# A change to a kernel

A Trainium2 kernel in Tile for eight cores. Each change is traced through the code before it is run; then its result is given, and at the end why.

## The inputs

From the reference program:

~~~python
kernel_name = 'mk_recurrent_d2_jaxref_r8_7eacc9'
~~~

The reference program's inputs, by name, type and shape, before any split over the cores:

~~~text
L0_attn_x: bfloat16 [4, 512, 128]
L0_attn_Wq: bfloat16 [128, 128]
L0_attn_Wk: bfloat16 [128, 128]
L0_attn_Wv: bfloat16 [128, 128]
L0_attn_Wo: bfloat16 [128, 128]
L0_attn_bo: bfloat16 [128]
L0_attn_wk_comp: bfloat16 [16]
L0_attn_wv_comp: bfloat16 [16]
L0_attn_pe: bfloat16 [16, 128]
L0_attn_Wg: bfloat16 [128, 3]
L0_attn_bg: bfloat16 [3]
L0_ffn_W1: bfloat16 [8, 128, 512]
L0_ffn_b1: bfloat16 [8, 512]
L0_ffn_W2: bfloat16 [8, 512, 128]
L0_ffn_b2: bfloat16 [8, 128]
L0_ffn_Wr: bfloat16 [128, 8]
L0_ffn_br: bfloat16 [8]
L1_attn_ln_w: bfloat16 [128]
L1_attn_ln_b: bfloat16 [128]
L1_attn_W_qkv: bfloat16 [128, 384]
L1_attn_b_qkv: bfloat16 [384]
L1_attn_W_proj: bfloat16 [128, 128]
L1_attn_b_proj: bfloat16 [128]
L1_ffn_gate_w: bfloat16 [128, 8]
L1_ffn_gate_b: bfloat16 [8]
L1_ffn_w1: bfloat16 [8, 128, 512]
L1_ffn_b1: bfloat16 [8, 512]
L1_ffn_w2: bfloat16 [8, 512, 128]
L1_ffn_b2: bfloat16 [8, 128]
~~~

## The kernel

This version passes the check below. Parts that the changes do not touch are left out, as marked.

~~~python
import functools
import ml_dtypes
import numpy as np
import concourse.bass as bass
import concourse.tile as tile
from concourse import mybir
from concourse.libnrt import (
    PhysicalAddress,
    get_dma_mask_from_physical,
    logical_to_physical_core_id,
)
F32 = mybir.dt.float32
BF = mybir.dt.bfloat16
# ... lines 14 to 16 left out
AX = mybir.AxisListType
BIG = 1.0e30
# ... lines 19 to 24 stand in the diff
    return np.ascontiguousarray(a.astype(ml_dtypes.bfloat16))
@functools.cache
def _tables():
# ... lines 28 to 78 stand in the diff
    return arm.logical % 8, phys
def _target(arm, rank):
    me, phys = _ranks(arm)
    pa = PhysicalAddress.from_phys(phys[rank], node_id=arm.node_id_4)
    return dict(
        pid=pa.pnc,
        routing_id=pa.rid,
        dma_engine_mask=get_dma_mask_from_physical(int(arm) % 128, phys[rank]),
    )
def kernel(tc, ins, outs):
# ... lines 89 to 105 stand in the diff
            return sb.tile(list(shape), dt, name=f"{name or 't'}_{cnt[0]}")
# ... lines 107 to 112 stand in the diff
        def mm(o, l, r, start, stop, chk=False):
# ... lines 114 to 231 stand in the diff
            bt = T([128, 1], F32, name + "b")
            v.memset(bt[:], bias)
            sc.activation(l[:], var, AF.Ln, scale=scale, bias=bt[:])
            r = T([128, rows], F32, name)
            sc.activation(r[:], l[:], AF.Exp, scale=sgn)
            return r, l
        W3s = T([128, 256], BF, "W3s")
        w3p = W3[:, 0:256].rearrange("p (a two) -> p a two", two=2)
# ... lines 240 to 250 stand in the diff
        v.tensor_copy(RT[:, :, 64:72], wblk[:, 1, :].unsqueeze(1).to_broadcast([128, 4, 8]))
        v.tensor_tensor(
            RT[:, :, 0:64].rearrange("p t (f b) -> p t f b", f=8),
            trig.unsqueeze(3).to_broadcast([128, 4, 8, 8]),
# ... lines 255 to 283 stand in the diff
        v.tensor_copy(glg[:], lgp[:, :, 0:3])
        m8 = T([128, 2, 8], F32, "m8")
# ... lines 286 to 288 left out
        v.tensor_tensor(rmask[:], sr[:], m8[:, :, 1:2].to_broadcast([128, 2, 8]), ALU.is_ge)
        rd = T([128, 2, 8], F32, "rd")
        v.tensor_tensor(rd[:], sr[:], m8[:, :, 0:1].to_broadcast([128, 2, 8]), ALU.subtract)
        rex = T([128, 2, 8], F32, "rex")
        sc.activation(rex[:], rd[:], AF.Exp)
        v.tensor_tensor(rex[:], rex[:], rmask[:], ALU.mult)
# ... lines 295 to 313 stand in the diff
                xnT[:, 256:512].unsqueeze(1).to_broadcast([128, 2, 256]),
                ALU.mult,
            )
        y0 = ACC([128, 2, 128])
        hT = T([128, 8, 4, 256], BF, "hT0")
        w1, w2 = W1s[0], W2s[0]
# ... lines 320 to 329 stand in the diff
                    mm(hp[:, k, :], b1v[:, e, :, c], rwT[:], False, True)
                sc.activation(hT[:, e, 2 * c2 : 2 * c2 + 2, :], hp[:], AF.Relu)
        def ffn0_down(e):
            for c in range(4):
                for t in range(2):
                    mm(
                        y0[:, t, :],
                        hT[:, e, c, 128 * t : 128 * t + 128],
                        w2[:, e, c, :],
                        False,
                        e == 7 and c == 3,
                    )
# ... lines 342 to 351 left out
        kT = T([128, 512], BF, "kT")
        v.tensor_tensor(kT[:], qk_s[:, 0, :], qk_s[:, 1, :], ALU.add)
        q12 = T([128, 2, 256], BF, "q12")
        v.tensor_tensor(q12[:, 0, :], qp[:, 0, :], Ct[:, 256:512], ALU.mult)
        v.tensor_tensor(q12[:, 1, :], qp[:, 1, :], St[:, 256:512], ALU.mult)
        qT = T([128, 256], BF, "qT")
        v.tensor_tensor(qT[:], q12[:, 0, :], q12[:, 1, :], ALU.add)
        qbd = T([128, 8, 4, 32], BF, "qbd")
        v.tensor_tensor(
            qbd[:],
            qT[:].rearrange("p (j q) -> p j q", j=8).unsqueeze(2).to_broadcast([128, 8, 4, 32]),
            hm.unsqueeze(1).unsqueeze(3).to_broadcast([128, 8, 4, 32]),
# ... lines 364 to 373 stand in the diff
            G[:],
# ... lines 375 to 382 stand in the diff
        mm(Up[:], W3[:, 128:256], G[:, 0:4, :, :], True, False)
        mm(Up[:], W3s[:, 128:256], G[:, 4:8, :, :], False, True)
        Uq = PS([128, 4])
        mm(Uq[:], W3[:, 0:128], Gqs[:, 0:4], True, False)
        mm(Uq[:], W3s[:, 0:128], Gqs[:, 4:8], False, True)
        Um = T([128, 4, 32], F32, "Um")
        v.tensor_tensor(Um[:], Up[:], fm.unsqueeze(2).to_broadcast([128, 4, 32]), ALU.mult)
        Uqm = T([128, 4], F32, "Uqm")
        v.tensor_tensor(Uqm[:], Uq[:], fm, ALU.mult)
        ckf = T([128, 32], F32, "ckf")
        v.reduce_sum(ckf[:], Um[:].rearrange("p f n -> p n f"), axis=AX.X)
# ... lines 394 to 397 left out
        kcs = T([128, 48], BF, "kcs")
        v.tensor_scalar(kcs[:, 0:32], ckf[:], pecs[:], None, ALU.add)
        impp = PS([128, 32])
        mm(impp[:], qsb[:].to_broadcast([128, 128]), kcs[:, 0:32], True, True)
# ... lines 402 to 404 left out
        v.max(im8[:], imps[:])
        ix8 = T([128, 8], U32, "ix8")
# ... lines 407 to 440 stand in the diff
                j = 4 * hh + k
                mm(vp[:, k, :], xnT[:, 224 + 32 * j : 288 + 32 * j], W3[:, 256:384], True, True)
            sc.activation(
                Vw[:, 4 * hh : 4 * hh + 4, :, 0:8],
                vp[:].rearrange("p j (h d) -> p j h d", h=16),
# ... lines 446 to 456 stand in the diff
        v.reduce_max(gmx[:], glg[:], axis=AX.X)
        v.tensor_tensor(glg[:], glg[:], gmx[:].unsqueeze(2).to_broadcast([128, 2, 3]), ALU.subtract)
        gex = T([128, 2, 3], F32, "gex")
        sc.activation(gex[:], glg[:], AF.Exp)
        gsm = T([128, 2], F32, "gsm")
        v.reduce_sum(gsm[:], gex[:], axis=AX.X)
        v.reciprocal(gsm[:], gsm[:])
        gat = T([128, 2, 3], F32, "gat")
        v.tensor_tensor(gat[:], gex[:], gsm[:].unsqueeze(2).to_broadcast([128, 2, 3]), ALU.mult)
        oT = T([128, 256], BF, "oT")
        PTs = []
        def l0_rows(t):
            R = T([128, 4, 4, 7], F32, "R")
            for i in range(4):
                P = slice(32 * i, 32 * i + 32)
                rp = PS([128, 4, 112])
                mm(rp[:], rep[P, :], msk2[P, 4 * t : 4 * t + 4, :], True, False)
                for k in range(4):
                    j = 4 * t + k
                    qa = qbd[P, j].rearrange("p c q -> p (c q)")
                    mm(rp[:, k, 0:64], qa, kT[P, 224 + 32 * j : 288 + 32 * j], False, False)
                    mm(rp[:, k, 64:112], qa, kcs[P, :], False, k == 3)
                v.tensor_reduce(
                    R[:, i, :, :], rp[:].rearrange("p j (s k) -> p j s k", k=16), AX.X, ALU.max
                )
            M3 = T([128, 4, 4, 3], F32, "M3")
            v.tensor_reduce(M3[:, :, :, 0:1], R[:, :, :, 0:4], AX.X, ALU.max)
            v.tensor_reduce(M3[:, :, :, 1:2], R[:, :, :, 4:6], AX.X, ALU.max)
            v.tensor_copy(M3[:, :, :, 2:3], R[:, :, :, 6:7])
            v.tensor_scalar(
                negm0[t][:, :, 0:12],
                M3[:].rearrange("p i j s -> p i (j s)"),
                -0.1 * BIG,
                -1.0,
                ALU.max,
                ALU.mult,
            )
            nTp = PS([128, 128], BF)
            te.transpose(nTp[:], negm0[t][:].rearrange("p i r -> p (i r)"), ident)
            nT = T([128, 128], BF, "nT")
            v.tensor_copy(nT[:], nTp[:])
            return nT
        def l0_exp(t, nT):
# ... lines 500 to 506 stand in the diff
                    mm(tp[:, k, :], msk2[P, j, :], rep[P, :], k == 0, False)
                    mm(tp[:, k, :], Aseg[P, k, :], nT[P, :], False, False)
                    mm(tp[0:64, k, :], kT[P, 224 + 32 * j : 288 + 32 * j], qa, False, False)
                    mm(tp[64:112, k, :], kcs[P, :], qa, False, k == 3)
                sc.activation(
                    PT[:, i, :, :, :],
                    tp[:].rearrange("p j (c q) -> p j c q", c=4),
                    AF.Exp,
                    scale=SCALE,
# ... lines 516 to 522 stand in the diff
                    h = 4 * i + c
                    for k in range(4):
                        j = 4 * t + k
                        Q = slice(32 * k, 32 * k + 32)
                        te.matmul(
                            ow[Q, h, :], PT[0:64, i, k, c, :], Vw[:, j, h, :], start=True, stop=True,
                            skip_group_check=True, tile_position=(0, 32 * k),
                        )
                        te.matmul(
                            ocs[Q, h, :], PT[64:112, i, k, c, :], Vcs[64:112, h, :], start=True, stop=True,
# ... lines 533 to 546 left out
            v.tensor_tensor(
                o3[:, 2], ow[:, :, 0:8], den[:, 2].unsqueeze(2).to_broadcast([128, 16, 8]), ALU.mult
# ... lines 549 to 551 left out
            v.tensor_tensor(o01[:], fl[:, 0], fl[:, 1], ALU.add)
            v.tensor_tensor(o01[:], o01[:], fl[:, 2], ALU.add)
            oTp = PS([128, 128], BF)
            te.transpose(oTp[:], o01[:], ident)
# ... lines 556 to 562 stand in the diff
            yc = T([128, 2, 128], F32, name + "y")
            v.tensor_scalar(yc[:], src, -40.0, None, ALU.max)
            sc.activation(e1[:], yc[:], AF.Exp, scale=-1.0)
            sc.activation(e1[:], e1[:], AF.Ln, bias=1.0)
            sc.activation(e1[:], e1[:], AF.Exp, scale=-1.0)
# ... lines 568 to 591 stand in the diff
            v.bn_stats(st6[:], x1[:, t, :])
            v.bn_aggr(mv1[:, t, :], st6[:])
        rs, lrs = rsqrt(mv1[:, :, 1], 2, scale=1.0 + EPS, bias=EPS * EPS, name="rs1")
        rstd1, _ = rsqrt(mv1[:, :, 1], 2, name="rstd1")
        irs = T([128, 2], F32, "irs")
        sc.activation(irs[:], lrs[:], AF.Exp, scale=0.5)
        ir2 = T([128, 2], F32, "ir2")
        v.tensor_tensor(ir2[:], irs[:], rstd1[:], ALU.mult)
# ... lines 600 to 610 left out
        for arm in tc.SwitchCoreId([mybir.EngineType.Pool], n=256):
            me, _ = _ranks(arm)
            cc.remote_dma(zoth[:], zT[:], remote_sem=cc.sems[0], **_target(arm, me ^ 1))
            cc.wait_inc(cc.sems[0], 16, acquire=[zoth[:]])
# ... lines 615 to 617 left out
        v.tensor_scalar(Wl[:], Wqkv[:], lnw32[:], None, ALU.mult)
        bcp = PS([128, 2])
        for k in range(2):
            mm(bcp[:, k : k + 1], Wqkv[:, 128 * k : 128 * k + 128], lnwb[:, 1:2], True, True)
        bcol = T([128, 2], F32, "bcol")
# ... lines 623 to 630 stand in the diff
        lg = T([128, 2, 8], F32, "lg")
        for t in range(2):
            v.scalar_tensor_tensor(lg[:, t, :], lp[:, t, :], ir2[:, t : t + 1], gb[:], ALU.mult, ALU.add)
# ... lines 634 to 639 left out
        v.tensor_tensor(ld[:], lg[:], n8[:, :, 0:1].to_broadcast([128, 2, 8]), ALU.subtract)
# ... lines 641 to 658 left out
        v.tensor_tensor(
            oh[:],
            iota8.unsqueeze(1).to_broadcast([128, 2, 8]),
            dif[:].unsqueeze(2).to_broadcast([128, 2, 8]),
            ALU.is_equal,
        )
        v.tensor_copy(wpad[:, :, 32:40], oh[:])
        v.tensor_tensor(lsum[:], lsum[:], ir2[:], ALU.mult)
        v.tensor_tensor(lex[:], lex[:], oh[:], ALU.mult)
# ... lines 668 to 679 stand in the diff
        v.tensor_scalar(q1[:], qp1[:], bcol[:, 0:1], None, ALU.add)
        qb1 = T([128, 4, 256], BF, "qb1")
        v.tensor_tensor(
            qb1[:],
            q1[:].unsqueeze(1).to_broadcast([128, 4, 256]),
            hm.unsqueeze(2).to_broadcast([128, 4, 256]),
# ... lines 686 to 709 stand in the diff
                zT[:].unsqueeze(1).to_broadcast([128, 2, 256]),
                ALU.mult,
# ... lines 712 to 738 stand in the diff
                        hT1[:, c, 128 * t : 128 * t + 128],
                        w2[:, 4 * eh : 4 * eh + 4, c, :],
# ... lines 741 to 743 left out
                v.tensor_tensor(
                    ys[:, t, 4 * eh : 4 * eh + 4, :],
                    yp[:],
                    oh[:, t, 4 * eh : 4 * eh + 4].unsqueeze(2).to_broadcast([128, 4, 128]),
# ... lines 748 to 793 stand in the diff
            v.tensor_tensor(
                on[:].rearrange("p (h d) -> p h d", h=16),
                o[:, :, 0:8],
                rc[:].unsqueeze(2).to_broadcast([128, 16, 8]),
                ALU.mult,
            )
            oTp = PS([128, 128], BF)
            te.transpose(oTp[:], on[:], ident)
            oT1 = T([128, 128], BF, "oT1")
# ... lines 803 to 823 stand in the diff
~~~

## The check

Each version is built for the chip and then run in the instruction-level simulator with its race detector on. The run must end, and the outputs must be finite and agree with the reference within bounds. A version can fail by a data race, a semaphore race, a deadlock, NaN or inf, wrong values, a read of memory that it has not written, or a refusal by the build. The simulator fills memory that was never written with NaN and refuses most reads of bytes that still belong to an earlier tile. Tile gives a tile its slot at its first write; tiles of one tag take their slots in the order in which the code first writes them, while other ready work may be reordered; a deadlock over slots is found when the kernel is built. The race detector takes semaphore waits and drains, with what follows from them, as order. Queue order serves between TensorE's matmuls and transposes, except in the row-tile case below; on another engine it does not order a compute instruction's write after an earlier compute instruction's read, whatever the distance. It also counts as data races, when nothing orders them, two engines on one PSUM bank and 32-partition quadrant, reads included; two matmuls from different row tiles of one tiling mode into one bank and quadrant; and two Pool instructions in which different Q7 cores both read or both write the same 16 partitions, the cores being counted from each operand's start partition. A wait on an engine's compute instruction covers its earlier compute instructions. Most reads of SBUF or PSUM bytes last written under another tensor's name are refused, padding included.

## Change 1, to the kernel above

~~~diff
--- before.py
+++ after.py
@@ -19,6 +19,7 @@
 SCALE = float(1.0 / np.sqrt(8.0))
 EPS = 1e-5
 GROUPS = [list(range(8))]
+ACT_SET = 6
 def input_shard_spec():
     return {"L0_attn_x": (("core_a", "core_b"), None, None)}
 def _bf(a):
@@ -28,51 +29,52 @@
     inv = 1.0 / 10000.0 ** (np.arange(4, dtype=np.float32) * 2.0 / 8)
     d = np.arange(128)
     f_of_d = (d % 8) // 2
-    cs, trig, mask, stab = [], [], [], []
+    cs, mask, stab = [], [], []
     for half in range(2):
         pos = np.concatenate([(1 - half) * 256 + np.arange(256), half * 256 + np.arange(256)])
         ang = pos[:, None].astype(np.float32) * inv[None, :]
         C, S = np.cos(ang), np.sin(ang)
         cs.append(np.concatenate([C.T[f_of_d], S.T[f_of_d]], axis=1))
-        tg = np.concatenate([C, S], axis=1).reshape(4, 128, 8).transpose(1, 0, 2)
-        trig.append(tg.reshape(128, 32))
         r = np.arange(32)[:, None]
-        mk = np.zeros((32, 8, 112), np.float32)
+        mk = np.zeros((32, 8, 96), np.float32)
         kk = np.arange(64)[None, :]
-        n = np.arange(32)
-        act = np.where(n < 16, (1 - half) * 16 + n, half * 16 + n - 16)[None, :]
+        n = np.arange(32)[None, :]
         for j in range(8):
             ok = (kk <= r + 32) & (kk > r)
             if half == 0 and j == 0:
                 ok = ok & (kk >= 32)
-            mk[:, j, 0:64] = np.where(ok, 0.0, -BIG)
+            mk[:, j, 0:64] = ~ok
             s = half * 256 + 32 * j + r
-            mk[:, j, 64:96] = np.where((act + 1) * 16 <= s, 0.0, -BIG)
-        mask.append(np.tile(mk.reshape(32, 896), (4, 1)))
-        st = half * 256 + 32 * np.arange(8)[None, :] + (np.arange(128) % 32)[:, None]
-        stab.append(np.concatenate([st, np.full((128, 1), 16.0 * half)], axis=1))
-    half_bf = np.stack([np.concatenate([cs[h], trig[h], mask[h]], axis=1) for h in range(2)])
-    half_f32 = np.stack(stab).astype(np.float32)
+            mk[:, j, 64:96] = (n + 1) * 16 > s
+        mask.append(np.tile(mk.reshape(32, 768), (4, 1)))
+        stab.append(half * 256 + 32 * np.arange(8)[None, :] + (d % 32)[:, None])
+    ang = np.arange(512)[:, None].astype(np.float32) * inv[None, :]
+    trig = np.concatenate([np.cos(ang), np.sin(ang)], axis=1).reshape(4, 128, 8).transpose(1, 0, 2)
     ident = np.eye(128, dtype=np.float32)
     rep = np.zeros((128, 128), np.float32)
     for i in range(4):
         for c in range(4):
-            rep[32 * i + np.arange(32), 32 * c + np.arange(32)] = 1
+            rep[32 * i + np.arange(32), 32 * c + np.arange(32)] = -BIG
     A = np.zeros((128, 4, 112), np.float32)
     for i in range(4):
         for j in range(4):
             A[32 * i + 3 * j + 0, j, 0:64] = 1
             A[32 * i + 3 * j + 1, j, 64:96] = 1
             A[32 * i + 3 * j + 2, j, 96:112] = 1
-    hm = (((d % 32) // 8)[:, None] == np.arange(4)[None, :]).astype(np.float32)
-    fm = (f_of_d[:, None] == np.arange(4)[None, :]).astype(np.float32)
+    c4 = np.arange(4)[None, :]
+    hm = (((d % 32) // 8)[:, None] == c4).astype(np.float32)
+    em = ((d % 32)[:, None] == (8 * c4 + 8) % 32).astype(np.float32)
+    fm = (f_of_d[:, None] == c4).astype(np.float32)
     ind = ((d // 16)[:, None] == np.arange(8)[None, :]).astype(np.float32)
-    com_bf = np.concatenate([ident, rep, A.reshape(128, 448), hm, fm, ind], axis=1)
+    ind16 = (d[:, None] == (d % 16)[None, :]).astype(np.float32)
+    com_a = np.concatenate([ident, ind16, hm, fm, ind, trig.reshape(128, 32)], axis=1)
+    com_b = np.concatenate([rep, A.reshape(128, 448)], axis=1)
     cneg = np.tile((-1e-30 * (np.arange(8) + 1))[None, :], (128, 1))
     iota8 = np.tile(np.arange(8)[None, :], (128, 1))
     kk16 = np.tile((np.arange(16) % 8)[None, :], (128, 1))
-    com_f32 = np.concatenate([cneg, iota8, kk16], axis=1).astype(np.float32)
-    return _bf(half_bf), half_f32, _bf(com_bf), com_f32
+    com_f32 = np.concatenate([cneg, iota8, kk16, hm, em, ident[:, 0:8]], axis=1)
+    half_f32 = np.stack([np.concatenate([com_f32, t], axis=1) for t in stab]).astype(np.float32)
+    return _bf(np.stack(cs)), _bf(np.stack(mask)), half_f32, _bf(com_a), _bf(com_b)
 def _ranks(arm):
     base = arm.logical - arm.logical % 8
     phys = [logical_to_physical_core_id(base + q, arm.node_id_4, trn_type="TRN2") for q in range(8)]
@@ -89,17 +91,19 @@
     nc = tc.nc
     out = outs[0]
     v, sc, g, te = nc.vector, nc.scalar, nc.gpsimd, nc.tensor
-    half_bf_np, half_f32_np, com_bf_np, com_f32_np = _tables()
-    t_half_bf = nc.inline_tensor(half_bf_np, name="t_half_bf")
+    cs_np, mask_np, half_f32_np, com_a_np, com_b_np = _tables()
+    t_cs = nc.inline_tensor(cs_np, name="t_cs")
+    t_mask = nc.inline_tensor(mask_np, name="t_mask")
     t_half_f32 = nc.inline_tensor(half_f32_np, name="t_half_f32")
-    t_com_bf = nc.inline_tensor(com_bf_np, name="t_com_bf")
-    t_com_f32 = nc.inline_tensor(com_f32_np, name="t_com_f32")
+    t_com_a = nc.inline_tensor(com_a_np, name="t_com_a")
+    t_com_b = nc.inline_tensor(com_b_np, name="t_com_b")
     pid = nc.partition_id()
     half = pid % 2
     sb_cm = tc.sbuf_pool(name="sb", bufs=1)
-    ps_cm = tc.psum_pool(name="ps", bufs=6)
+    ps_cm = tc.psum_pool(name="ps", bufs=4)
+    f_cm = tc.psum_pool(name="pf", bufs=2)
     acc_cm = tc.psum_pool(name="acc", bufs=2)
-    with sb_cm as sb, ps_cm as psp, acc_cm as accp:
+    with sb_cm as sb, ps_cm as psp, f_cm as fp, acc_cm as accp:
         cnt = [0]
         def T(shape, dt=BF, name=None):
             cnt[0] += 1
@@ -107,6 +111,9 @@
         def PS(shape, dt=F32):
             cnt[0] += 1
             return psp.tile(list(shape), dt, name=f"ps_{cnt[0]}", tag="ps")
+        def PF(shape, dt=F32):
+            cnt[0] += 1
+            return fp.tile(list(shape), dt, name=f"pf_{cnt[0]}", tag="pf")
         def ACC(shape, dt=F32):
             cnt[0] += 1
             return accp.tile(list(shape), dt, name=f"acc_{cnt[0]}", tag="acc")
@@ -114,118 +121,137 @@
             return te.matmul(o, l, r, start=start, stop=stop, skip_group_check=not chk)
         x_in = ins["L0_attn_x"]
         xr = T([128, 4, 128], BF, "x")
-        nc.sync.dma_start(
-            out=xr[:, 2:4, :],
-            in_=x_in[0, bass.ds(half * 256, 256), :].rearrange("(t p) d -> p t d", p=128),
-        )
-        nc.sync.dma_start(
-            out=xr[:, 0:2, :],
-            in_=x_in[0, bass.ds((1 - half) * 256, 256), :].rearrange("(t p) d -> p t d", p=128),
-        )
-        com = T([128, 720], BF, "com")
-        sc.dma_start(out=com[:], in_=t_com_bf[:, :])
+        nc.sync.dma_start(out=xr[:], in_=x_in[0, :, :].rearrange("(t p) d -> p t d", p=128))
+        com = T([128, 304], BF, "com")
+        sc.dma_start(out=com[:], in_=t_com_a[:, :])
+        sc.add_instruction(
+            mybir.InstLoadActFuncSet(
+                name=nc.get_next_instruction_name(), act_func_set_id=ACT_SET, ins=[], outs=[]
+            )
+        )
         ident = com[:, 0:128]
-        rep = com[:, 128:256]
-        Aseg = com[:, 256:704].rearrange("p (j k) -> p j k", j=4)
-        hm = com[:, 704:708]
-        fm = com[:, 708:712]
-        ind = com[:, 712:720]
+        ind16 = com[:, 128:256]
+        hm = com[:, 256:260]
+        fm = com[:, 260:264]
+        ind = com[:, 264:272]
+        trig = com[:, 272:304].rearrange("p (t f) -> p t f", t=4)
         W3 = T([128, 384], BF, "W3")
-        sc.dma_start(out=W3[:, 0:128], in_=ins["L0_attn_Wq"][:, :])
-        sc.dma_start(out=W3[:, 128:256], in_=ins["L0_attn_Wk"][:, :])
+        nc.sync.dma_start(out=W3[:, 128:256], in_=ins["L0_attn_Wk"][:, :])
+        nc.sync.dma_start(out=W3[:, 0:128], in_=ins["L0_attn_Wq"][:, :])
+        cst = T([128, 1024], BF, "cst")
+        nc.sync.dma_start(out=cst[:], in_=t_cs[bass.ds(half, 1), :, :].squeeze(0))
+        Ct, St = cst[:, 0:512], cst[:, 512:1024]
+        hf = T([128, 56], F32, "hf")
+        nc.sync.dma_start(out=hf[:], in_=t_half_f32[bass.ds(half, 1), :, :].squeeze(0))
+        cneg, iota8, kk16 = hf[:, 0:8], hf[:, 8:16], hf[:, 16:32]
+        hm32, em32, id8, spos = hf[:, 32:36], hf[:, 36:40], hf[:, 40:48], hf[:, 48:56]
         sc.dma_start(out=W3[:, 256:384], in_=ins["L0_attn_Wv"][:, :])
-        hb = T([128, 1952], BF, "hb")
-        nc.sync.dma_start(out=hb[:], in_=t_half_bf[bass.ds(half, 1), :, :].squeeze(0))
-        Ct = hb[:, 0:512]
-        St = hb[:, 512:1024]
-        trig = hb[:, 1024:1056].rearrange("p (t f) -> p t f", t=4)
-        mask = hb[:, 1056:1952].rearrange("p (j k) -> p j k", j=8)
-        hf = T([128, 9], F32, "hf")
-        nc.sync.dma_start(out=hf[:], in_=t_half_f32[bass.ds(half, 1), :, :].squeeze(0))
-        cf = T([128, 32], F32, "cf")
-        nc.sync.dma_start(out=cf[:], in_=t_com_f32[:, :])
-        cneg, iota8, kk16 = cf[:, 0:8], cf[:, 8:16], cf[:, 16:32]
+        W1s, W2s = [], []
+        for L in range(2):
+            W1s.append(T([128, 8, 512], BF, f"w1_{L}"))
+            W2s.append(T([128, 8, 4, 128], BF, f"w2_{L}"))
+        def load_w(L, n1, n2):
+            for hh in range(2):
+                es = slice(4 * hh, 4 * hh + 4)
+                nc.sync.dma_start(out=W1s[L][:, es, :], in_=ins[n1][es, :, :].rearrange("e p h -> p e h"))
+            for hh in range(2):
+                es = slice(4 * hh, 4 * hh + 4)
+                nc.sync.dma_start(
+                    out=W2s[L][:, es, :, :], in_=ins[n2][es, :, :].rearrange("e (p c) d -> p e c d", c=4)
+                )
+        wkv = T([128, 2], BF, "wkv")
+        v.memset(wkv[:], 0.0)
+        pe = T([128, 128], BF, "pe")
+        v.memset(pe[:], 0.0)
+        rowb = T([128, 400], BF, "rowb")
+        v.memset(rowb[:], 0.0)
+        g.dma_start(out=wkv[0:16, 0:1], in_=ins["L0_attn_wk_comp"][:].unsqueeze(1))
+        g.dma_start(out=wkv[0:16, 1:2], in_=ins["L0_attn_wv_comp"][:].unsqueeze(1))
         Wgr = T([128, 11], BF, "Wgr")
         g.dma_start(out=Wgr[:, 0:3], in_=ins["L0_attn_Wg"][:, :])
         g.dma_start(out=Wgr[:, 3:11], in_=ins["L0_ffn_Wr"][:, :])
-        bgr = T([1, 11], BF, "bgr")
-        g.dma_start(out=bgr[:, 0:3], in_=ins["L0_attn_bg"][:].unsqueeze(0))
-        g.dma_start(out=bgr[:, 3:11], in_=ins["L0_ffn_br"][:].unsqueeze(0))
-        wcol = T([128, 2], BF, "wcol")
-        for k, nme in enumerate(("L0_attn_wk_comp", "L0_attn_wv_comp")):
-            for r in range(8):
-                g.dma_start(out=wcol[16 * r : 16 * r + 16, k : k + 1], in_=ins[nme][:].unsqueeze(1))
-        pe = T([16, 128], BF, "pe")
-        g.dma_start(out=pe[:], in_=ins["L0_attn_pe"][:, :])
-        W1s, W2s = [], []
-        for L, n1, n2 in ((0, "L0_ffn_W1", "L0_ffn_W2"), (1, "L1_ffn_w1", "L1_ffn_w2")):
-            w1 = T([128, 8, 512], BF, f"w1_{L}")
-            w2 = T([128, 8, 4, 128], BF, f"w2_{L}")
-            for hh in range(2):
-                es = slice(4 * hh, 4 * hh + 4)
-                nc.sync.dma_start(out=w1[:, es, :], in_=ins[n1][es, :, :].rearrange("e p h -> p e h"))
-            for hh in range(2):
-                es = slice(4 * hh, 4 * hh + 4)
-                nc.sync.dma_start(
-                    out=w2[:, es, :, :], in_=ins[n2][es, :, :].rearrange("e (p c) d -> p e c d", c=4)
-                )
-            W1s.append(w1)
-            W2s.append(w2)
+        g.dma_start(out=rowb[0:1, 0:3], in_=ins["L0_attn_bg"][:].unsqueeze(0))
+        g.dma_start(out=rowb[0:1, 3:11], in_=ins["L0_ffn_br"][:].unsqueeze(0))
+        g.dma_start(out=pe[0:16, :], in_=ins["L0_attn_pe"][:, :])
+        comb = T([128, 576], BF, "comb")
+        nc.sync.dma_start(out=comb[:], in_=t_com_b[:, :])
+        rep = comb[:, 0:128]
+        Aseg = comb[:, 128:576].rearrange("p (j k) -> p j k", j=4)
+        msk2 = T([128, 8, 112], BF, "msk2")
+        nc.sync.dma_start(
+            out=msk2[:, :, 0:96],
+            in_=t_mask[bass.ds(half, 1), :, :].squeeze(0).rearrange("p (j k) -> p j k", j=8),
+        )
+        load_w(0, "L0_ffn_W1", "L0_ffn_W2")
+        b1pad = T([128, 512], BF, "b1pad")
+        g.memset(b1pad[:], 0.0)
+        b2pad = T([128, 128], BF, "b2pad")
+        g.memset(b2pad[:], 0.0)
+        g.dma_start(out=b1pad[0:8, :], in_=ins["L0_ffn_b1"][:, :])
+        g.dma_start(out=b2pad[0:8, :], in_=ins["L0_ffn_b2"][:, :])
+        g.dma_start(out=rowb[0:1, 16:144], in_=ins["L0_attn_bo"][:].unsqueeze(0))
         Wo = T([128, 128], BF, "Wo")
-        sc.dma_start(out=Wo[:], in_=ins["L0_attn_Wo"][:, :])
-        bo = T([1, 128], BF, "bo")
-        g.dma_start(out=bo[:], in_=ins["L0_attn_bo"][:].unsqueeze(0))
-        b1bd = T([8, 8, 512], BF, "b1bd")
-        v.memset(b1bd[:], 0.0)
+        nc.sync.dma_start(out=Wo[:], in_=ins["L0_attn_Wo"][:, :])
+        xo = T([128, 2, 128], BF, "xo")
+        nc.sync.dma_start(
+            out=xo[:],
+            in_=x_in[0, bass.ds(half * 256, 256), :].rearrange("(t p) d -> p t d", p=128),
+        )
+        b1bd = T([128, 8, 512], BF, "b1bd")
         for e in range(8):
-            g.dma_start(out=b1bd[e : e + 1, e, :], in_=ins["L0_ffn_b1"][e : e + 1, :])
-        b2_0 = T([8, 128], BF, "b2_0")
-        g.dma_start(out=b2_0[:], in_=ins["L0_ffn_b2"][:, :])
+            g.tensor_scalar(b1bd[:, e, :], b1pad[:], id8[:, e : e + 1], None, ALU.mult)
+        Wqkv = T([128, 384], BF, "Wqkv")
+        nc.sync.dma_start(out=Wqkv[:], in_=ins["L1_attn_W_qkv"][:, :])
+        load_w(1, "L1_ffn_w1", "L1_ffn_w2")
+        Wp = T([128, 128], BF, "Wp")
+        nc.sync.dma_start(out=Wp[:], in_=ins["L1_attn_W_proj"][:, :])
         lnwb = T([128, 2], BF, "lnwb")
         g.dma_start(out=lnwb[:, 0:1], in_=ins["L1_attn_ln_w"][:].unsqueeze(1))
         g.dma_start(out=lnwb[:, 1:2], in_=ins["L1_attn_ln_b"][:].unsqueeze(1))
-        Wqkv = T([128, 384], BF, "Wqkv")
-        sc.dma_start(out=Wqkv[:], in_=ins["L1_attn_W_qkv"][:, :])
         bqk = T([128, 2], BF, "bqk")
-        g.dma_start(out=bqk[:, 0:1], in_=ins["L1_attn_b_qkv"][0:128].unsqueeze(1))
-        g.dma_start(out=bqk[:, 1:2], in_=ins["L1_attn_b_qkv"][128:256].unsqueeze(1))
+        g.dma_start(out=bqk[:], in_=ins["L1_attn_b_qkv"][0:256].rearrange("(k p) -> p k", p=128))
         bv = T([1, 128], BF, "bv")
         g.dma_start(out=bv[:], in_=ins["L1_attn_b_qkv"][256:384].unsqueeze(0))
-        Wp = T([128, 128], BF, "Wp")
-        sc.dma_start(out=Wp[:], in_=ins["L1_attn_W_proj"][:, :])
-        bp = T([1, 128], BF, "bp")
-        g.dma_start(out=bp[:], in_=ins["L1_attn_b_proj"][:].unsqueeze(0))
         gw = T([128, 8], BF, "gw")
         g.dma_start(out=gw[:], in_=ins["L1_ffn_gate_w"][:, :])
         gb = T([128, 8], BF, "gb")
         g.dma_start(out=gb[:], in_=ins["L1_ffn_gate_b"][:].partition_broadcast(128))
-        b1_1 = T([8, 512], BF, "b1_1")
-        g.dma_start(out=b1_1[:], in_=ins["L1_ffn_b1"][:, :])
-        b2_1 = T([8, 128], BF, "b2_1")
-        g.dma_start(out=b2_1[:], in_=ins["L1_ffn_b2"][:, :])
-        ones = T([128, 128], BF, "ones")
-        v.memset(ones[:], 1.0)
+        b1o = T([128, 512], BF, "b1o")
+        g.memset(b1o[:], 0.0)
+        b2o = T([128, 128], BF, "b2o")
+        g.memset(b2o[:], 0.0)
+        g.dma_start(out=b1o[32:40, :], in_=ins["L1_ffn_b1"][:, :])
+        g.dma_start(out=b2o[32:40, :], in_=ins["L1_ffn_b2"][:, :])
+        g.dma_start(out=rowb[0:1, 144:272], in_=ins["L1_attn_b_proj"][:].unsqueeze(0))
+        onerow = ident[:, 0:1].to_broadcast([128, 128])
+        rwp = T([128, 2, 128], BF, "rwp")
+        v.memset(rwp[:], 0.0)
+        xcs = T([128, 128], BF, "xcs")
+        v.memset(xcs[:], 0.0)
+        wvp = T([128, 128], BF, "wvp")
+        v.memset(wvp[:], 0.0)
         Vw = T([64, 8, 16, 9], BF, "Vw")
-        g.memset(Vw[:], 1.0)
+        v.memset(Vw[:], 1.0)
         Vcs = T([128, 16, 18], BF, "Vcs")
-        g.memset(Vcs[:], 0.0)
-        g.memset(Vcs[64:96, :, 8:9], 1.0)
-        g.memset(Vcs[96:128, :, 17:18], 1.0)
+        v.memset(Vcs[:], 0.0)
+        v.memset(Vcs[64:96, :, 8:9], 1.0)
+        v.memset(Vcs[96:128, :, 17:18], 1.0)
+        negm0 = [T([128, 4, 32], BF, "negm0") for _ in range(2)]
+        for t in range(2):
+            v.memset(negm0[t][:], 0.0)
         V1 = T([128, 4, 16, 9], BF, "V1")
         g.memset(V1[:], 1.0)
-        negm0 = [T([128, 4, 32], BF, "negm0") for _ in range(2)]
-        negm1 = [[T([128, 4, 32], BF, "negm1") for _ in range(4)] for _ in range(2)]
-        for t in range(2):
-            g.memset(negm0[t][:], 0.0)
-            for c in range(4):
-                g.memset(negm1[t][c][:], 0.0)
-        wpad = T([128, 2, 64], BF, "wpad")
+        negm1 = T([128, 2, 4, 4, 32], BF, "negm1")
+        g.memset(negm1[:], 0.0)
+        wpad = T([128, 2, 128], BF, "wpad")
         g.memset(wpad[:], 0.0)
-        every = T([128, 7, 2, 128], BF, "every")
-        g.memset(every[:], 0.0)
+        every = [T([128, 7, 128], BF, "every") for _ in range(2)]
+        for t in range(2):
+            g.memset(every[t][:], 0.0)
         zoth = T([128, 256], BF, "zoth")
-        g.memset(zoth[:], 0.0)
-        cc_cm = tc.collective(replica_groups=GROUPS, shared_outs=[zoth[:], every[:]], sems=2)
+        cc_cm = tc.collective(
+            replica_groups=GROUPS, shared_outs=[zoth[:], every[0][:], every[1][:]], sems=3
+        )
         cc = cc_cm.__enter__()
         def rsqrt(var, rows, scale=1.0, bias=EPS, sgn=-0.5, name="rs"):
             l = T([128, rows], F32, name + "l")
@@ -240,11 +266,15 @@
         w3sp = W3s[:].rearrange("p (a two) -> p a two", two=2)
         v.tensor_scalar(w3sp[:, :, 0], w3p[:, :, 1], -1.0, None, ALU.mult)
         v.tensor_copy(w3sp[:, :, 1], w3p[:, :, 0])
+        wcx = PS([128, 2])
+        mm(wcx[:], ind16, wkv[:], True, True)
+        pec = PS([128, 1])
+        mm(pec[:], pe[:], wkv[:, 0:1], True, True)
         wblk = T([128, 2, 8], F32, "wblk")
         v.tensor_tensor(
             wblk[:],
             ind.unsqueeze(1).to_broadcast([128, 2, 8]),
-            wcol[:].unsqueeze(2).to_broadcast([128, 2, 8]),
+            wcx[:].unsqueeze(2).to_broadcast([128, 2, 8]),
             ALU.mult,
         )
         RT = T([128, 4, 72], BF, "RT")
@@ -255,29 +285,28 @@
             wblk[:, 0, :].unsqueeze(1).unsqueeze(1).to_broadcast([128, 4, 8, 8]),
             ALU.mult,
         )
-        pec = PS([128, 1])
-        mm(pec[:], pe[:], wcol[0:16, 0:1], True, True)
         pecs = T([128, 1], F32, "pecs")
         v.tensor_copy(pecs[:], pec[:])
+        v.tensor_copy(wvp[0:16, 64:96], wkv[0:16, 1:2].to_broadcast([16, 32]))
         mv = T([128, 4, 2], F32, "mv")
         xn = T([128, 4, 128], BF, "xn")
-        for t in (2, 3, 0, 1):
+        for t in range(4):
             st6 = T([128, 6], F32, "st6")
             v.bn_stats(st6[:], xr[:, t, :])
             v.bn_aggr(mv[:, t, :], st6[:])
         rstd, _ = rsqrt(mv[:, :, 1], 4, name="rstd0")
-        for t in (2, 3, 0, 1):
+        for t in range(4):
             v.tensor_scalar(xn[:, t, :], xr[:, t, :], mv[:, t, 0:1], rstd[:, t : t + 1], ALU.subtract, ALU.mult)
         xTp = PS([128, 512], BF)
-        for t in (2, 3, 0, 1):
+        for t in range(4):
             te.transpose(xTp[:, 128 * t : 128 * t + 128], xn[:, t, :], ident)
         xnT = T([128, 512], BF, "xnT")
-        v.tensor_copy(xnT[:, 256:512], xTp[:, 256:512])
-        v.tensor_copy(xnT[:, 0:256], xTp[:, 0:256])
+        v.tensor_copy(xnT[:, 256:512], xTp[:, bass.ds(half * 256, 256)])
+        v.tensor_copy(xnT[:, 0:256], xTp[:, bass.ds((1 - half) * 256, 256)])
         lgp = PS([128, 2, 11])
         for t in range(2):
             mm(lgp[:, t, :], xnT[:, 256 + 128 * t : 384 + 128 * t], Wgr[:], True, False)
-            mm(lgp[:, t, :], ones[0:1, :], bgr[:], False, True)
+            mm(lgp[:, t, :], onerow, rowb[:, 0:11], False, True)
         sr = T([128, 2, 8], F32, "sr")
         v.tensor_tensor(sr[:], lgp[:, :, 3:11], cneg.unsqueeze(1).to_broadcast([128, 2, 8]), ALU.max)
         glg = T([128, 2, 3], F32, "glg")
@@ -295,19 +324,18 @@
         rsum = T([128, 2], F32, "rsum")
         v.reduce_sum(rsum[:], rex[:], axis=AX.X)
         v.reciprocal(rsum[:], rsum[:])
-        rw = T([128, 2, 8], BF, "rw")
-        v.tensor_tensor(rw[:], rex[:], rsum[:].unsqueeze(2).to_broadcast([128, 2, 8]), ALU.mult)
-        rwTp = PS([8, 256], BF)
-        for t in range(2):
-            te.transpose(rwTp[:, 128 * t : 128 * t + 128], rw[:, t, :], ident)
-        rwT = T([8, 256], BF, "rwT")
+        v.tensor_tensor(rwp[:, :, 0:8], rex[:], rsum[:].unsqueeze(2).to_broadcast([128, 2, 8]), ALU.mult)
+        rwTp = PS([128, 256], BF)
+        for t in range(2):
+            te.transpose(rwTp[:, 128 * t : 128 * t + 128], rwp[:, t, :], ident)
+        rwT = T([128, 256], BF, "rwT")
         v.tensor_copy(rwT[:], rwTp[:])
         xe = T([128, 8, 256], BF, "xe")
         for e2 in range(4):
-            bp_ = PS([128, 2, 256])
+            bp_ = PF([128, 2, 256])
             for k in range(2):
                 e = 2 * e2 + k
-                mm(bp_[:, k, :], ident[0:8, e : e + 1].to_broadcast([8, 128]), rwT[:], True, True)
+                mm(bp_[:, k, :], ident[:, e : e + 1].to_broadcast([128, 128]), rwT[:], True, True)
             v.tensor_tensor(
                 xe[:, 2 * e2 : 2 * e2 + 2, :],
                 bp_[:],
@@ -320,10 +348,10 @@
         w1v = w1[:].rearrange("p e (q c) -> p e q c", c=4)
         b1v = b1bd[:].rearrange("p e (q c) -> p e q c", c=4)
         for t in range(2):
-            mm(y0[:, t, :], rwT[:, 128 * t : 128 * t + 128], b2_0[:], t == 0, False)
+            mm(y0[:, t, :], rwT[:, 128 * t : 128 * t + 128], b2pad[:], t == 0, False)
         def ffn0_up(e):
             for c2 in range(2):
-                hp = PS([128, 2, 256])
+                hp = PF([128, 2, 256])
                 for k in range(2):
                     c = 2 * c2 + k
                     mm(hp[:, k, :], w1v[:, e, :, c], xe[:, e, :], True, False)
@@ -364,10 +392,10 @@
             ALU.mult,
         )
         Gp = PS([128, 4, 80])
-        for t in (2, 3, 0, 1):
+        for t in range(4):
             mm(Gp[:, t, 0:72], xn[:, t, :], RT[:, t, :], True, True)
         Gq = PS([128, 8])
-        for n_, t in enumerate((2, 3, 0, 1)):
+        for n_, t in enumerate(range(4)):
             mm(Gq[:], xn[:, t, :], trig[:, t, :], n_ == 0, n_ == 3)
         G = T([128, 8, 4, 8], BF, "G")
         sc.activation(
@@ -375,8 +403,7 @@
             Gp[:, :, 0:64].rearrange("p t (f b) -> p f t b", f=8),
             AF.Copy,
         )
-        xcs = T([128, 48], BF, "xcs")
-        sc.activation(xcs[:, 0:32].rearrange("p (t b) -> p t b", t=4), Gp[:, :, 64:72], AF.Copy)
+        sc.activation(xcs[:, 64:96].rearrange("p (t b) -> p t b", t=4), Gp[:, :, 64:72], AF.Copy)
         Gqs = T([128, 8], BF, "Gqs")
         sc.activation(Gqs[:], Gq[:], AF.Copy)
         Up = PS([128, 4, 32])
@@ -407,34 +434,26 @@
         v.max_index(ix8[:], im8[:], imps[:])
         for i in range(2):
             idx = v.value_load(ix8[0:1, i : i + 1], min_val=0, max_val=31)
-            v.tensor_copy(kcs[:, 32 + 8 * i : 40 + 8 * i], kT[:, bass.ds(idx * 16, 8)])
-            v.tensor_copy(xcs[:, 32 + 8 * i : 40 + 8 * i], xnT[:, bass.ds(idx * 16, 8)])
+            col = (idx * 16 + (1 - half) * 256) % 512
+            v.tensor_copy(kcs[:, 32 + 8 * i : 40 + 8 * i], kT[:, bass.ds(col, 8)])
+            v.tensor_copy(xcs[:, 96 + 8 * i : 104 + 8 * i], xnT[:, bass.ds(col, 8)])
         ixf = T([128, 2], F32, "ixf")
         v.tensor_copy(ixf[:], ix8[:, 0:2])
-        v.tensor_scalar(ixf[:], ixf[:], 16.0, None, ALU.mult)
-        wrap = T([128, 2], F32, "wrap")
-        sh = T([128, 1], F32, "sh")
-        v.tensor_scalar(sh[:], hf[:, 8:9], -16.0, 256.0, ALU.mult, ALU.add)
-        v.tensor_scalar(ixf[:], ixf[:], sh[:], None, ALU.add)
-        v.tensor_scalar(wrap[:], ixf[:], 512.0, -512.0, ALU.is_ge, ALU.mult)
-        v.tensor_tensor(ixf[:], ixf[:], wrap[:], ALU.add)
         pos = T([128, 2, 8], F32, "pos")
-        v.tensor_tensor(
+        v.scalar_tensor_tensor(
             pos[:],
             ixf[:].unsqueeze(2).to_broadcast([128, 2, 8]),
+            16.0,
             kk16.rearrange("p (i k) -> p i k", i=2),
+            ALU.mult,
             ALU.add,
         )
-        psm = T([128, 8, 16], F32, "psm")
         v.tensor_tensor(
-            psm[:],
+            msk2[:, :, 96:112],
             pos[:].rearrange("p i k -> p (i k)").unsqueeze(1).to_broadcast([128, 8, 16]),
-            hf[:, 0:8].unsqueeze(2).to_broadcast([128, 8, 16]),
+            spos.unsqueeze(2).to_broadcast([128, 8, 16]),
             ALU.is_gt,
         )
-        msk2 = T([128, 8, 112], BF, "msk2")
-        g.tensor_copy(msk2[:, :, 0:96], mask[:, :, 0:96])
-        v.tensor_scalar(msk2[:, :, 96:112], psm[:], -BIG, None, ALU.mult)
         for hh in range(2):
             vp = PS([64, 4, 128])
             for k in range(4):
@@ -446,11 +465,8 @@
                 AF.Copy,
             )
         vcp = PS([128, 128])
-        wvp = T([16, 48], BF, "wvp")
-        v.memset(wvp[:], 0.0)
-        v.tensor_copy(wvp[:, 0:32], wcol[0:16, 1:2].to_broadcast([16, 32]))
-        mm(vcp[64:112, :], xcs[:], W3[:, 256:384], True, False)
-        mm(vcp[64:112, :], wvp[:], pe[:], False, True)
+        mm(vcp[:], xcs[:], W3[:, 256:384], True, False)
+        mm(vcp[:], wvp[:], pe[:], False, True)
         v.tensor_copy(Vcs[64:96, :, 0:8], vcp[64:96, :].rearrange("p (h d) -> p h d", h=16))
         v.tensor_copy(Vcs[96:112, :, 9:17], vcp[96:112, :].rearrange("p (h d) -> p h d", h=16))
         gmx = T([128, 2], F32, "gmx")
@@ -500,7 +516,7 @@
             PT = T([112, 4, 4, 4, 32], BF, "PT")
             for i in range(4):
                 P = slice(32 * i, 32 * i + 32)
-                tp = PS([112, 4, 128])
+                tp = PF([112, 4, 128])
                 for k in range(4):
                     j = 4 * t + k
                     qa = qbd[P, j].rearrange("p c q -> p (c q)")
@@ -516,7 +532,7 @@
                 )
             return PT
         def l0_pv(t, PT):
-            ow = PS([128, 16, 9])
+            ow = ACC([128, 16, 9])
             ocs = PS([128, 16, 18])
             for i in range(4):
                 for c in range(4):
@@ -556,7 +572,7 @@
             v.tensor_copy(oT[:, 128 * t : 128 * t + 128], oTp[:])
             s0 = PS([128, 128])
             mm(s0[:], oT[:, 128 * t : 128 * t + 128], Wo[:], True, False)
-            mm(s0[:], ones[0:1, :], bo[:], False, True)
+            mm(s0[:], onerow, rowb[:, 16:144], False, True)
             return s0
         def silu(src, name):
             e1 = T([128, 2, 128], F32, name + "e")
@@ -568,24 +584,22 @@
             gt = T([128, 2, 128], F32, name + "g")
             v.tensor_tensor(gt[:], e1[:], src, ALU.mult)
             return gt
-        for e in range(4):
+        nT0 = l0_rows(0)
+        nT1 = l0_rows(1)
+        PT0 = l0_exp(0, nT0)
+        PT1 = l0_exp(1, nT1)
+        for e in range(8):
             ffn0_up(e)
-        nT0 = l0_rows(0)
-        PT0 = l0_exp(0, nT0)
-        nT1 = l0_rows(1)
-        PT1 = l0_exp(1, nT1)
-        for e in range(4):
-            ffn0_down(e)
-        for e in range(4, 8):
-            ffn0_up(e)
-            ffn0_down(e)
+            if e:
+                ffn0_down(e - 1)
+        ffn0_down(7)
         g0 = silu(y0[:], "g0")
         x1 = T([128, 2, 128], F32, "x1")
         for t, PT in ((0, PT0), (1, PT1)):
             s0 = l0_pv(t, PT)
             tmp = T([128, 128], F32, "tmp")
             v.tensor_tensor(tmp[:], g0[:, t, :], s0[:], ALU.mult)
-            v.tensor_tensor(x1[:, t, :], tmp[:], xr[:, 2 + t, :], ALU.add)
+            v.tensor_tensor(x1[:, t, :], tmp[:], xo[:, t, :], ALU.add)
         mv1 = T([128, 2, 2], F32, "mv1")
         for t in range(2):
             st6 = T([128, 6], F32, "st6b")
@@ -623,8 +637,7 @@
         v.tensor_tensor(bcol[:], bcp[:], bqk[:], ALU.add)
         bvp = PS([1, 128])
         mm(bvp[:], lnwb[:, 1:2], Wqkv[:, 256:384], True, True)
-        bvr = T([1, 128], BF, "bvr")
-        v.tensor_tensor(bvr[:], bvp[:], bv[:], ALU.add)
+        v.tensor_tensor(rowb[0:1, 272:400], bvp[:], bv[:], ALU.add)
         lp = PS([128, 2, 8])
         for t in range(2):
             mm(lp[:, t, :], zT[:, 128 * t : 128 * t + 128], gw[:], True, True)
@@ -668,12 +681,11 @@
         v.tensor_tensor(
             wpad[:, :, 0:8], lex[:], lsum[:].unsqueeze(2).to_broadcast([128, 2, 8]), ALU.mult
         )
-        wTp = PS([64, 256], BF)
+        wTp = PS([128, 256], BF)
         for t in range(2):
             te.transpose(wTp[:, 128 * t : 128 * t + 128], wpad[:, t, :], ident)
-        wT = T([64, 256], BF, "wT")
+        wT = T([128, 256], BF, "wT")
         v.tensor_copy(wT[:], wTp[:])
-        oh_bf = wpad[:, :, 32:40]
         qp1 = PS([128, 256])
         mm(qp1[:], Wl[:, 0:128], zT[:], True, True)
         q1 = T([128, 256], BF, "q1")
@@ -686,24 +698,31 @@
             ALU.mult,
         )
         k1 = T([128, 512], BF, "k1")
+        k1x = T([128, 4, 512], BF, "k1x")
         def kv1(src, o):
             kp_ = PS([128, 256])
             mm(kp_[:], Wl[:, 128:256], src, True, True)
             sc.activation(k1[:, 256 * o : 256 * o + 256], kp_[:], AF.Identity, bias=bcol[:, 1:2])
+            for c in range(4):
+                eng = g if c % 2 or o == 0 else v
+                ks = slice(256 * o, 256 * o + 256)
+                eng.tensor_scalar(
+                    k1x[:, c, ks], k1[:, ks], hm32[:, c : c + 1], em32[:, c : c + 1], ALU.mult, ALU.add
+                )
             vp_ = PS([128, 2, 128])
             for t in range(2):
                 mm(vp_[:, t, :], src[:, 128 * t : 128 * t + 128], Wl[:, 256:384], True, False)
-                mm(vp_[:, t, :], ones[0:1, :], bvr[:], False, True)
+                mm(vp_[:, t, :], onerow, rowb[:, 272:400], False, True)
             sc.activation(
                 V1[:, 2 * o : 2 * o + 2, :, 0:8], vp_[:].rearrange("p t (h d) -> p t h d", h=16), AF.Copy
             )
         kv1(zT[:], 0)
         xe1 = T([128, 8, 256], BF, "xe1")
         for e2 in range(4):
-            bp_ = PS([128, 2, 256])
+            bp_ = PF([128, 2, 256])
             for k in range(2):
                 e = 2 * e2 + k
-                mm(bp_[:, k, :], ident[0:8, e : e + 1].to_broadcast([8, 128]), wT[0:8, :], True, True)
+                mm(bp_[:, k, :], ident[:, e : e + 1].to_broadcast([128, 128]), wT[:], True, True)
             v.tensor_tensor(
                 xe1[:, 2 * e2 : 2 * e2 + 2, :],
                 bp_[:],
@@ -712,27 +731,21 @@
             )
         w1, w2 = W1s[1], W2s[1]
         w1v1 = w1[:].rearrange("p e (q c) -> p e q c", c=4)
-        b1v1 = b1_1[:].rearrange("p (q c) -> p q c", c=4)
-        ohT = wT[32:40, :]
-        b1o = T([40, 512], BF, "b1o")
-        g.dma_start(out=b1o[32:40, :], in_=ins["L1_ffn_b1"][:, :])
         b1ov = b1o[:].rearrange("p (q c) -> p q c", c=4)
-        b2o = T([40, 128], BF, "b2o")
-        g.dma_start(out=b2o[32:40, :], in_=ins["L1_ffn_b2"][:, :])
         hT1 = T([128, 4, 256], BF, "hT1")
         for c2 in range(2):
-            hp = PS([128, 2, 256])
+            hp = PF([128, 2, 256])
             for k in range(2):
                 c = 2 * c2 + k
                 for e in range(8):
                     mm(hp[:, k, :], w1v1[:, e, :, c], xe1[:, e, :], e == 0, False)
-                mm(hp[:, k, :], b1ov[32:40, :, c], ohT, False, True)
+                mm(hp[:, k, :], b1ov[:, :, c], wT[:], False, True)
             sc.activation(hT1[:, 2 * c2 : 2 * c2 + 2, :], hp[:], AF.Relu)
         y1 = ACC([128, 2, 128])
         ys = T([128, 2, 8, 128], BF, "ys")
         for t in range(2):
             for eh in range(2):
-                yp = PS([128, 4, 128])
+                yp = PF([128, 4, 128])
                 for c in range(4):
                     mm(
                         yp[:],
@@ -748,46 +761,41 @@
                     ALU.mult,
                 )
         for t in range(2):
-            mm(y1[:, t, :], wT[32:40, 128 * t : 128 * t + 128], b2o[32:40, :], t == 0, False)
+            mm(y1[:, t, :], wT[:, 128 * t : 128 * t + 128], b2o[:], t == 0, False)
         for t in range(2):
             for e in range(8):
                 mm(y1[:, t, :], ident, ys[:, t, e, :], False, e == 7)
         g1 = silu(y1[:], "g1")
         kv1(zoth[:], 1)
-        res = T([128, 2, 128], BF, "res")
-        def l1_unit(t, c, o):
+        res = [T([128, 128], BF, "res") for _ in range(2)]
+        def l1_rows(t, c):
+            row = (8 * c + 8) % 32
             for i in range(4):
                 P = slice(32 * i, 32 * i + 32)
                 rp = PS([128, 512])
                 mm(rp[:], qb1[P, c, 128 * t : 128 * t + 128], k1[P, :], True, True)
                 with nc.allow_low_precision(reason="softmax shift"):
-                    v.tensor_reduce(negm1[t][c][:, i, 0:1], rp[:], AX.X, ALU.max, negate=True)
-            nTp = PS([128, 128], BF)
-            te.transpose(nTp[:], negm1[t][c][:].rearrange("p i r -> p (i r)"), ident)
-            nT = T([128, 128], BF, "nT1")
-            v.tensor_copy(nT[:], nTp[:])
+                    v.tensor_reduce(negm1[:, t, c, i, row : row + 1], rp[:], AX.X, ALU.max, negate=True)
+            nTp = ACC([128, 128], BF)
+            te.transpose(nTp[:], negm1[:, t, c].rearrange("p i r -> p (i r)"), ident)
+            qx = T([128, 128], BF, "qx")
+            v.tensor_tensor(qx[:], nTp[:], qb1[:, c, 128 * t : 128 * t + 128], ALU.add)
+            return qx
+        def l1_exp(t, c, qx):
             PT = T([128, 4, 4, 128], BF, "PT1")
             for i in range(4):
                 P = slice(32 * i, 32 * i + 32)
-                tp = PS([128, 4, 128])
+                tp = PF([128, 4, 128])
                 for kt in range(4):
-                    mm(tp[:, kt, :], ones[32 * i : 32 * i + 32, :], nT[P, :], kt == 0, False)
-                    mm(
-                        tp[:, kt, :],
-                        k1[P, 128 * kt : 128 * kt + 128],
-                        qb1[P, c, 128 * t : 128 * t + 128],
-                        False,
-                        kt == 3,
-                    )
+                    mm(tp[:, kt, :], k1x[P, c, 128 * kt : 128 * kt + 128], qx[P, :], kt == 0, kt == 3)
                 sc.activation(PT[:, i, :, :], tp[:], AF.Exp, scale=SCALE)
+            return PT
+        def l1_pv(c, PT, o):
             for i in range(4):
                 h = 4 * i + c
                 for kt in range(4):
                     mm(o[:, h, :], PT[:, i, kt, :], V1[:, kt, h, :], kt == 0, kt == 3)
-        for t in range(2):
-            o = ACC([128, 16, 9])
-            for c in range(4):
-                l1_unit(t, c, o)
+        def l1_out(t, o):
             rc = T([128, 16], F32, "rc")
             v.reciprocal(rc[:], o[:, :, 8])
             on = T([128, 128], BF, "on")
@@ -803,21 +811,37 @@
             v.tensor_copy(oT1[:], oTp[:])
             sp = PS([128, 128])
             mm(sp[:], oT1[:], Wp[:], True, False)
-            mm(sp[:], ones[0:1, :], bp[:], False, True)
+            mm(sp[:], onerow, rowb[:, 144:272], False, True)
             s1 = T([128, 128], F32, "s1")
             v.tensor_tensor(s1[:], z[:, t, :], sp[:], ALU.add)
             v.tensor_tensor(s1[:], s1[:], g1[:, t, :], ALU.mult)
-            v.tensor_tensor(res[:, t, :], s1[:], x1[:, t, :], ALU.add)
-        for arm in tc.SwitchCoreId([mybir.EngineType.Pool], n=256):
-            me, phys = _ranks(arm)
-            if me != 0:
-                cc.remote_dma(every[:, me - 1, :, :], res[:], remote_sem=cc.sems[1], **_target(arm, 0))
-            else:
-                n_in = sum(get_dma_mask_from_physical(phys[q], phys[0]).bit_count() for q in range(1, 8))
-                cc.wait_inc(cc.sems[1], n_in, acquire=[every[:]])
+            v.tensor_tensor(res[t][:], s1[:], x1[:, t, :], ALU.add)
+            for arm in tc.SwitchCoreId([mybir.EngineType.Pool], n=256):
+                me, phys = _ranks(arm)
+                if me != 0:
+                    cc.remote_dma(
+                        every[t][:, me - 1, :], res[t][:], remote_sem=cc.sems[1 + t], **_target(arm, 0)
+                    )
+                else:
+                    n_in = sum(
+                        get_dma_mask_from_physical(phys[q], phys[0]).bit_count() for q in range(1, 8)
+                    )
+                    cc.wait_inc(cc.sems[1 + t], n_in, acquire=[every[t][:]])
+        us = [(t, c) for t in range(2) for c in range(4)]
+        os_ = [ACC([128, 16, 9]), None]
+        qxs = {0: l1_rows(*us[0]), 1: l1_rows(*us[1])}
+        for n, (t, c) in enumerate(us):
+            PT = l1_exp(t, c, qxs[n])
+            if n + 2 < 8:
+                qxs[n + 2] = l1_rows(*us[n + 2])
+            if n == 4:
+                os_[1] = ACC([128, 16, 9])
+            l1_pv(c, PT, os_[t])
+            if c == 3:
+                l1_out(t, os_[t])
         cc_cm.__exit__(None, None, None)
         of = out[:, :, :].rearrange("b s d -> (b s) d")
-        nc.sync.dma_start(out=of[0:256, :].rearrange("(t p) d -> p t d", p=128), in_=res[:])
-        nc.sync.dma_start(
-            out=of[256:2048, :].rearrange("(r t p) d -> p r t d", p=128, t=2), in_=every[:]
-        )
+        rest = of[256:2048, :].rearrange("(r t p) d -> p r t d", p=128, t=2)
+        for t in range(2):
+            nc.sync.dma_start(out=of[128 * t : 128 * t + 128, :], in_=res[t][:])
+            nc.sync.dma_start(out=rest[:, :, t, :], in_=every[t][:])
~~~

### Trace

1. Diff in order.
 - `_tables`: mask becomes 0/1, `rep` becomes -BIG, token order becomes natural, and `ind16`, `em`, `hm32`, `id8` are new.
 - Pools: `ps` 6→4, new `pf` 2, `acc` 2.
 - Loads: one x DMA plus `xo`; zero-padded `wkv`, `pe`, `rowb`, `b1pad`, `b2pad`, `b1o`, `b2o`; a table-load instruction; the `zoth` memset goes; `every` is split in two; `sems` 2→3.
 - L0: `wcx`, `xnT` by dynamic slice, padded `rwT`, `col`, `msk2`, `vcp`, `ow` in ACC, new call order.
 - L1: padded `wT`, `k1x`, `qx`, pipelined units, a result send per t.

2. Table widths. com_a: 128+128+4+4+8+32 = 304, as in `com`. com_b: 128+448 = 576. hf: 8+8+16+4+4+8+8 = 56, and the slices 32:36, 36:40, 40:48, 48:56 agree. Mask: 8·96 = 768, DMA'd to `msk2[:, :, 0:96]`; the rest comes from the `is_gt` write to 96:112 before `l0_rows` reads it. All 112 columns are written.

3. Does the mask keep its sign? `rep[P, :]` holds -BIG where it held 1, and `mk` holds 1 where it held -BIG. Either operand order in `rp` and `tp` gives -BIG·1. The token columns now hold 1 for pos > spos, again times -BIG. Equal to before.

4. Natural order. `xr` tile t is tokens 128t. `trig` uses positions 0..511 for both halves, so G and ckf carry natural block numbers, and the mask `(n + 1) * 16 > s` is natural too. `xnT[:, 256:512]` takes `xTp` at half*256, the own half; 0:256 takes the other. cs is built as [other, own], so `kT` keeps its rotated columns. Selected block idx: half 0, idx 3, col = 48+256 = 304, own token 48; idx 20: (320+256)%512 = 64, token 320 in the other half at 320-256 = 64. Half 1: col = 16·idx, correct for both halves. pos = 16·idx + k is natural and needs no wrap.

5. Is `bass.ds(col, 8)` in range? Real values are multiples of 16, at most 496, so the end is 504. A range computed from `% 512` alone would be 0..511, whose end 519 exceeds 512. Whether the builder makes such a check is not shown; the actual access is in bounds. It stays as a risk. `half` is now also used on VectorE; the printed code forms it from `nc.partition_id()` without naming an engine.

6. Zero-padded products. `ind16[k,m]` is k == m%16, so `wcx[m] = wkv[m%16]`, what eight DMAs made before. `pe` and `wkv` are memset whole and then filled in rows 0..15, so the 128-row sum adds zeros, not NaN. `onerow` is column 0 of ident broadcast: 1 in row 0 only. `rowb` is memset; row 0 is filled at 0:11, 16:144, 144:272 and, by `rowb[0:1, 272:400]`, the L1 v bias before `kv1`. No unwritten byte is read.

7. `rwp` and `wpad` are memset to 128 columns; transposed they give 128 rows, zero outside 0:8 (and 32:40). `ident[:, e : e + 1]` picks row e. `b1bd[:, e] = b1pad * id8[:, e]` leaves row e alone. `b1o`, `b2o` hold data in 32:40, meeting only the one-hot rows of `wT`. Values unchanged.

8. `vcp[:]` is now M=128: `xcs` columns 64:96 compressed, 96:112 selected, others zero. `wvp[0:16, 64:96]` adds the pe term to rows 64..95 only. The reads 64:96 and 96:112 match.

9. `k1x`/`qx`, with c=0: hm rows 0..7 of each 32, em row 8. c=3: hm 24..31, em row 0. `row` = (8c+8)%32 is the same, and qb1 is zero there, so k1x·qx = k·q - max. The bf16 sum of a value and zero is exact. `k1x` o=0 is all GpSimd; o=1 alternates; operands start at partition 0 and both scalars are fp32 SBUF columns. `nTp` in PSUM is read by VectorE only, one PSUM input. Legal.

10. Banks: 4+2+2 = 8. ACC: y0, ow0, ow1, y1, nTp0, nTp1, nTp2, then os_[0] at n=0 (it is written in `l1_pv`, after rows 2). At n=3 `l1_out` frees os_[0]; nTp6 at n=4, then os_[1]. At most two are live at once, and each nTp is freed by its own `qx`. PF tiles each go to one reader. PS peak near Gp, Gq, Up, Uq is four, with Gp and Gq freed by ACT copies that need no later PS tile. Lines 342–351 are left out, so the qp/kp count there cannot be formed. No cycle appears in what is printed.

11. Row tiles: each i in `l0_rows`, `l0_exp`, `l1_rows`, `l1_exp` has its own bank tile, reused only after its reader. In `l1_exp`, start at kt==0 clears the bank's bits and kt 1..3 overwrite, as the Trainium skill's PSUM page says of clear bits. In `l1_pv` each head's group ends before the next start; clearing bits keeps data. `ow` is fed from rows 0:64 only and `ocs` from 64:112, in different banks.

12. Does any core read `zoth` unwritten? Every core's arm sends zT to `me ^ 1` and then waits 16 with `acquire=[zoth[:]]` before `kv1(zoth[:], 1)`. The whole [128,256] arrives. The local first write is gone; whether `shared_outs` gives the tile its slot is not shown, and the Trainium skill does not say. `every` keeps its memset, needed by ranks 1–7, which store it unreceived.

13. Result sends: t uses `sems[1 + t]`, so the two rounds cannot fill each other's count; sems=3 covers 0,1,2. n_in adds mask popcounts for seven senders, once per t. Rank 0's Pool stalls mid-L1 at t=0, but the second half's matmuls, reduces and exps need no Pool work; `k1x` depends only on earlier data, and the block follows `res[0]`, which needs that `k1x`. The other ranks never wait on rank 0 after the z exchange. No circle.

14. `InstLoadActFuncSet` has no operands. The activations seen are Exp, Ln, Relu, Copy, Identity. The Trainium skill says exp and ln share a set and that the back end puts a load before each activation needing one; the number 6 is not confirmed.

15. Space: weights 32 KiB, PT1 8×4 = 32, hT 16, b1bd 8, each other tile smaller, in all below 208 KiB.

16. Weighing: values, PSUM order and semaphores close. The riskiest new access is `zoth` without its memset, closed by `cc.wait_inc(cc.sems[0], 16, acquire=[zoth[:]])`; next is a builder bound on `col`. Neither is shown to fail. The forecast is a pass.

Verdict before the run: it passes the check (chance of passing: 72 in 100).

### Result

The version passed the check.

## Why change 1 passed

A near version read memory that it had not written, or went out of bounds:

~~~text
concourse.bass_interp.WorkerFailure: Worker process crashed during simulation: 2 (exit code 1), 3 (exit code 1), 4 (exit code 1), 5 (exit code 1), 6 (exit code 1), 7 (exit code 1), 8 (exit code 1)
Worker 2 raised RuntimeError: Attempt to read data for sbuf tensor every_40_220 (id: 45) accessed memory that's uninitialized
(The other workers' errors are in this exception's `raised`, and on stderr.)
~~~

From that version to this one:

~~~diff
--- before.py
+++ after.py
@@ -247,4 +247,6 @@
         g.memset(wpad[:], 0.0)
         every = [T([128, 7, 128], BF, "every") for _ in range(2)]
+        for t in range(2):
+            g.memset(every[t][:], 0.0)
         zoth = T([128, 256], BF, "zoth")
         cc_cm = tc.collective(
~~~

The easiest break is the split of `every`. Only rank 0 receives results: the arm for `me != 0` sends to `_target(arm, 0)`, and only the other arm has `cc.wait_inc(cc.sems[1 + t], n_in, acquire=[every[t][:]])`. The closing loop is outside any arm, so every core runs `nc.sync.dma_start(out=rest[:, :, t, :], in_=every[t][:])`. On the seven other ranks nothing arrives in `every[t]`; a wait for a count would not fill it.

What fills those bytes is `g.memset(every[t][:], 0.0)` for both t. The near version differs only by lacking that loop, and its message says that a read of sbuf tensor `every_40_220` "accessed memory that's uninitialized". Workers 2 to 8 crashed and worker 1 is not listed, which fits ranks 1 to 7 failing and rank 0, the receiver, not. The reading access is likely the final store, since the printed code has no other local read of `every`. The deciding rule, that memory never written may as a rule not be read, comes from the check and the message.

`zoth` lost its memset safely: each core has its partner `me ^ 1` send the whole tile, and `acquire=[zoth[:]]` makes `kv1(zoth[:], 1)` wait for it.

On a chip. No chip run of this version is shown, and a pass in the simulator leaves that open.

The trace in hindsight. The forecast was right. Step 12 decided it: it states that the memset of `every` is needed by ranks 1–7, "which store it unreceived", though step 16 then names `zoth` as the riskiest access and leaves this one out.

Step 13 is false in "Rank 0's Pool stalls mid-L1 at t=0": by default `cc.wait_inc` executes nothing and holds no engine; later accesses of `every[t]` wait. Step 6 is false in "what eight DMAs made before": two names times eight blocks of 16 rows made sixteen.

The pass settles, for the checker, the doubts over `bass.ds(col, 8)`, `shared_outs` without a `zoth` memset, and `ACT_SET = 6`. Step 10 left part of the `ps` count on left-out lines; the build found no deadlock.

To carry over. When a buffer that only one rank receives is split or its memset moved, check that every rank which later stores it has written or received all that it stores; a memset may go only where each core that reads the tile has been sent or has written first all that it reads of it.
